# A change to a kernel

A Trainium2 kernel in raw Bass. Each change is traced through the code before it is run; then its result is given, and at the end why.

## The inputs

The reference program's inputs, by name, type and shape:

~~~text
x: float32 [128, 128, 384]
adj: float32 [128, 128, 128]
L0_gnn_Wq: float32 [384, 384]
L0_gnn_Wk: float32 [384, 384]
L0_gnn_Wv: float32 [384, 384]
L0_gnn_bv: float32 [384]
L0_gnn_Wo: float32 [384, 384]
L0_gnn_bo: float32 [384]
L1_gnn_Wq: float32 [384, 384]
L1_gnn_bq: float32 [384]
L1_gnn_Wk: float32 [384, 384]
L1_gnn_bk: float32 [384]
L1_gnn_Wv: float32 [384, 384]
L1_gnn_bv: float32 [384]
L1_gnn_beta: float32 []
~~~

## The kernel

This version passes the check below. Parts that the changes do not touch are left out, as marked.

~~~python
from contextlib import ExitStack
import concourse.bass as bass
from concourse import mybir
F32 = mybir.dt.float32
F32R = mybir.dt.float32r
ALU = mybir.AluOpType
ACT = mybir.ActivationFunctionType
AX_X = mybir.AxisListType.X
NG, N, D = 128, 128, 384
H, HD = 12, 32
P = 128
C = D // P
HC = H // C
NB = N // HD
PAIRS = NG // 2
G2 = 2 * N
EPS = 1e-5
MASKED = 9000000000000000.0
# ... lines 19 to 32 stand in the diff
BANK = {name: i % RING for i, name in enumerate(RING_USERS)}
class Pair:
    def __init__(self, r, off):
        self.r, self.off = r, off
        self.parity = off % 2
    def plus(self, d):
        return Pair(self.r, self.off + d)
    def index(self):
        return self.r + self.off
    def count(self, per_graph, g, plus):
        fixed = per_graph * (2 * self.off + g) + plus
        assert isinstance(self.r, int) or fixed > 0
        value = 2 * per_graph * self.r + fixed
        return max(value, 0) if isinstance(value, int) else value
    def loads(self, dmas):
        fixed = 16 * dmas * (self.off // 2 + 1)
        assert isinstance(self.r, int) or fixed > 0
        value = 8 * dmas * self.r + fixed
        return max(value, 0) if isinstance(value, int) else value
    def valid(self):
        return not isinstance(self.r, int) or 0 <= self.r + self.off < PAIRS
def is_peeled(r, off, n):
    return isinstance(r, int) and r + off == n
# ... lines 56 to 65 left out
def build(nc, x, adj, wts, bv0, bo0, bq1, bk1, bv1, beta, out):
    with ExitStack() as ctx:
        def sb(name, shape, dt=F32):
            return ctx.enter_context(nc.sbuf_tensor(name, shape, dt))
        def bank(name):
            return ctx.enter_context(nc.psum_tensor(name, [P, 512], F32))
        def sem(name):
            return ctx.enter_context(nc.semaphore(name))
        def sems(name, n=2):
            return [sem(f"{name}_{i}") for i in range(n)]
        NW, NS = 7, 2
        WV0, WQ0, WK0, WO0, WQ1, WK1, WV1 = range(NW)
        stage = sb("stage", [P, NS * C * D])
        w_stage = [stage[:, i * C * D:(i + 1) * C * D].rearrange("p (c o) -> p c o", c=C) for i in range(NS)]
        w_hi = [sb(f"w_hi{i}", [P, C, D], F32R) for i in range(NW)]
        w_lo = [sb(f"w_lo{i}", [P, C, D], F32R) for i in range(NW)]
        ident = sb("ident", [P, P])
        bv_row = [sb("bv0_row", [P, D]), sb("bv1_row", [P, D])]
        bo_row = sb("bo_row", [P, D])
        bqk1 = sb("bqk1", [P, 2, C])
# ... lines 86 to 101 stand in the diff
        neg_max = [sb(f"neg_max{l}", [P, H]) for l in range(2)]
        prob = [sb(f"prob{l}", [P, H, N]) for l in range(2)]
        row_sum = [sb(f"row_sum{l}", [P, H]) for l in range(2)]
        inv_sum0 = sb("inv_sum0", [P, H])
        inv_sum1 = [sb(f"inv_sum1_{g}", [P, H]) for g in range(2)]
        inv_raw0 = sb("inv_raw0", [P, H])
# ... lines 108 to 113 left out
        probT = [sb(f"prob{l}T", [P, NB, H, HD]) for l in range(2)]
        o0T_hi, o0T_lo = sb("o0T_hi", [P, C, N], F32R), sb("o0T_lo", [P, C, N], F32R)
        o1T = sb("o1T", [P, C, N])
        y = [sb(f"y{l}", [P, D]) for l in range(2)]
        stats = [sb(f"stats{l}", [P, 6]) for l in range(2)]
        mean_var = [sb(f"mean_var{l}", [P, 2]) for l in range(2)]
# ... lines 120 to 133 stand in the diff
        w_lo_done = sems("w_lo_done", NW)
# ... lines 135 to 141 stand in the diff
        pv_done = sems("pv_done")
        wo_done, ot_done = sem("wo_done"), sem("ot_done")
        xt_hi_done, x1t_hi_done, o0t_hi_done = sem("xt_hi_done"), sem("x1t_hi_done"), sem("o0t_hi_done")
        g_out = sems("g_out")
        exp_done = sems("exp_done")
        xt_lo_done, x1t_lo_done, o0t_lo_done = sem("xt_lo_done"), sem("x1t_lo_done"), sem("o0t_lo_done")
        v_out = sems("v_out")
        o1t_out = sem("o1t_out")
        neg_done = sems("neg_done")
        absmax_steps = sem("absmax_steps")
        fold_steps = sem("fold_steps")
        inv0_steps = sem("inv0_steps")
        flip_done = sems("flip_done")
        inv1_done = sem("inv1_done")
        y0_done, y1_att_done = sem("y0_done"), sem("y1_att_done")
        norm_stats = sems("norm_stats")
        x1_done, x2_done = sem("x1_done"), sem("x2_done")
        x_bo_done, bias0_done, bias1_steps = sem("x_bo_done"), sem("bias0_done"), sem("bias1_steps")
        rstd_steps = sems("rstd_steps")
        probn_done = sem("probn_done")
        y1_done = sem("y1_done")
        probT_loaded = sems("probT_loaded")
        block = ctx.enter_context(nc.Block())
        @block.sync
# ... lines 166 to 184 stand in the diff
                    for g in range(2):
                        sp.dma_start(adj1[:, g, :], adj[bass.ds(2 * q.index() + g, 1)].rearrange("g (j a) k -> a j (g k)", j=NB)
                                     ).then_inc(adj1_loaded, 16)
            def store(q, g):
                if q.valid():
                    sp.wait_ge(x2_done, q.count(1, g, 1))
                    sp.dma_start(out[bass.ds(2 * q.index() + g, 1)].rearrange("g (j a) d -> a j (g d)", j=NB), y[1][:]
                                 ).then_inc(stored, 16)
            def keep_x1(q):
                if q.valid():
                    b = q.parity
                    sp.wait_ge(x1_done, q.count(1, 1, 1))
                    sp.wait_ge(y1_done, q.plus(-2).count(1, 1, 1))
                    sp.dma_start(x1_late[b][:], x1[b][:]).then_inc(x1_kept[b], 16)
# ... lines 199 to 206 stand in the diff
            for layer, b_ in enumerate((bv0, bv1)):
                sp.dma_start(bv_row[layer][:], b_.partition_broadcast(P)).then_inc(bv_loaded, 16)
            load_adj0(Pair(0, 0))
# ... lines 210 to 217 stand in the diff
                             allow_slow_non_contiguous=True).then_inc(small_loaded, 16)
            for i in (WQ1, WK1, WV1):
                load_weights(i)
            def spread_probs(layer, q, g):
                if q.valid():
                    sp.wait_ge(flip_done[layer], q.count(1, g, 1))
                    sp.wait_ge(pv_done[layer], q.count(1, g, 1))
# ... lines 225 to 241 stand in the diff
        @block.tensor
        def _(pe):
            read = [(xt_lo_done, 0, 0, 0, 0)] * 4
            s_read = [(neg_done[0], 0, 0, 0, 0)] * HC
            def last_read(table, i, r):
                sem_, off, per, g, plus = table[i]
                return sem_, Pair(r, off).count(per, g, plus)
            def after_loop():
# ... lines 250 to 273 stand in the diff
                    pe.matmul(dst, a_hi(c), b_lo(c), start=False, stop=False)
                    mm = pe.matmul(dst, a_lo(c), b_hi(c), start=False, stop=(c == C - 1))
                return mm
            t_hi, t_lo = (xT_hi, x1T_hi), (xT_lo, x1T_lo)
            lo_done = (xt_lo_done, x1t_lo_done)
            def project_qk(layer, q, j, r):
                if q.valid():
                    name = f"g{layer}_{j}"
                    pe.wait_ge(*last_read(read, BANK[name], r))
                    read[BANK[name]] = (g_out[layer], q.off, 3, 0, j + 1)
                    pe.wait_ge(lo_done[layer], q.count(1, 1, 1))
                    wi = ((WQ0, WK0), (WQ1, WK1))[layer][j // C]
                    if is_peeled(r, q.off, 0):
                        pe.wait_ge(w_lo_done[wi], 1)
                    f = slice((j % C) * P, (j % C + 1) * P)
                    split_product(ring(name)[:, 0:G2], lambda c: w_hi[wi][:, c, f], lambda c: w_lo[wi][:, c, f],
                                  lambda c: t_hi[layer][:, c, :], lambda c: t_lo[layer][:, c, :]
                                  ).then_inc(g_done[layer], 1)
            def project_v(layer, q, g, r):
                if q.valid():
                    name = f"v{layer}_{g}"
                    pe.wait_ge(*last_read(read, BANK[name], r))
# ... lines 296 to 300 left out
                    split_product(ring(name)[:, 0:D], lambda c: t_hi[layer][:, c, m], lambda c: t_lo[layer][:, c, m],
                                  lambda c: w_hi[wi][:, c, :], lambda c: w_lo[wi][:, c, :]
                                  ).then_inc(v_done[layer], 1)
            def scores(layer, q, g, r):
                if q.valid():
                    pe.wait_ge(g_out[layer], q.count(3, 1, 3))
                    m = slice(g * N, (g + 1) * N)
                    for h in range(H):
                        c, j = divmod(h, HC)
                        if c == 0:
                            pe.wait_ge(*last_read(s_read, j, r))
                            s_read[j] = (neg_done[layer], q.off, H, g, C * (j + 1))
                        rows = slice(HD * j, HD * (j + 1))
                        mm = pe.matmul(s_bank[j][:, c * N:(c + 1) * N], qT[layer][q.parity][rows, c, m],
                                       kT[layer][q.parity][rows, c, m], start=True, stop=True)
                        if c == C - 1:
                            mm.then_inc(s_done[layer], 1)
            def attend(layer, q, g, r):
                if q.valid():
                    name = f"pv{layer}_{g}"
                    pe.wait_ge(*last_read(read, BANK[name], r))
                    read[BANK[name]] = ((o0t_lo_done, o1t_out)[layer], q.off, 1, g, 1)
                    pe.wait_ge(v_out[layer], q.count(1, g, 1))
                    pe.wait_ge(probT_loaded[layer], q.count(16 * NB, g, 16 * NB))
                    for c in range(C):
                        for j in range(HC):
                            f = slice(HD * (HC * c + j), HD * (HC * c + j + 1))
                            mm = pe.matmul(ring(name)[HD * j:HD * (j + 1), c * N:(c + 1) * N],
                                           v[layer][q.parity][:, g, f], probT[layer][:, :, HC * c + j, :],
                                           start=True, stop=True)
                    mm.then_inc(pv_done[layer], 1)
            def transpose_out1(q, g, r):
                if q.valid():
                    name = f"ot_{g}"
                    pe.wait_ge(*last_read(read, BANK[name], r))
                    read[BANK[name]] = (y1_att_done, q.off, 1, g, 1)
                    pe.wait_ge(o1t_out, q.count(1, g, 1))
                    for c in range(C):
                        mm = pe.transpose(ring(name)[:, c * P:(c + 1) * P], o1T[:, c, :], ident[:])
                    mm.then_inc(ot_done, 1)
            def project_out0(q, g, r):
                if q.valid():
                    name = f"wo_{g}"
                    pe.wait_ge(*last_read(read, BANK[name], r))
                    read[BANK[name]] = (y0_done, q.off, 1, g, 1)
                    pe.wait_ge(o0t_lo_done, q.count(1, g, 1))
                    if is_peeled(r, q.off, 0):
                        pe.wait_ge(w_lo_done[WO0], 1)
                    split_product(ring(name)[:, 0:D], lambda c: o0T_hi[:, c, :], lambda c: o0T_lo[:, c, :],
                                  lambda c: w_hi[WO0][:, c, :], lambda c: w_lo[WO0][:, c, :]
                                  ).then_inc(wo_done, 1)
            pe.wait_ge(ident_done, 2)
            def body(r, off):
# ... lines 354 to 361 stand in the diff
                project_qk(1, prev2, 4, r)
                scores(1, prev3, 1, r)
                project_qk(1, prev2, 5, r)
                project_out0(prev, 1, r)
                project_qk(0, nxt, 0, r)
                attend(1, prev3, 0, r)
                project_qk(0, nxt, 1, r)
# ... lines 369 to 383 stand in the diff
                project_qk(1, prev, 1, r)
                transpose_out1(prev3, 1, r)
                project_qk(1, prev, 2, r)
                project_v(1, prev, 0, r)
            iterations(pe, body, after_loop)
        @block.scalar
# ... lines 390 to 413 stand in the diff
                    act.wait_ge(wo_done, q.count(1, g, 0))
                    act.activation(o0T_hi[:], ring(f"pv0_{g}")[:, 0:D].rearrange("p (c n) -> p c n", c=C),
                                   ACT.Copy).then_inc(o0t_hi_done, 1)
            def qk_out(layer, q, j, r):
                if q.valid():
                    b, c = q.parity, j % C
                    if layer == 1 and is_peeled(r, q.off, 0):
                        act.wait_ge(const_done, 2)
                        act.wait_ge(small_loaded, 16 * 4)
                    act.wait_ge(g_done[layer], q.count(3, 0, j + 1))
                    act.wait_ge(s_done[layer], q.plus(-2).count(HC, 1, HC))
                    src = ring(f"g{layer}_{j}")[:, 0:G2]
                    if j >= C:
                        src = src.rearrange("p (g a j) -> p g a j", g=2, j=NB)
                        k_dst = kT[layer][b][:, c, :].rearrange("p (g j a) -> p g a j", g=2, j=NB)
                    if layer == 0:
                        dst = qT[0][b][:, c, :] if j < C else k_dst
                        ins = act.activation(dst, src, ACT.Copy, scale=SCALE0 if j < C else 1.0)
                    elif j < C:
                        ins = act.activation(qT[1][b][:, c, :], src, ACT.Identity, bias=bq1s[:, c:c + 1], scale=SCALE1)
                    else:
                        ins = act.activation(k_dst, src, ACT.Identity, bias=bqk1[:, 1, c:c + 1])
                    ins.then_inc(g_out[layer], 1)
            def out1T_out(q, g):
                if q.valid():
                    act.wait_ge(pv_done[1], q.count(1, g, 2))
                    act.wait_ge(ot_done, q.count(1, g, 0))
                    act.activation(o1T[:], ring(f"pv1_{g}")[:, 0:D].rearrange("p (c n) -> p c n", c=C), ACT.Copy
                                   ).then_inc(o1t_out, 1)
# ... lines 443 to 449 stand in the diff
            def norm_apply1(q, g):
                if q.valid():
                    act.wait_ge(rstd_steps[1], q.count(3, g, 3))
                    act.activation(y[1][:], y[1][:], ACT.Identity, bias=shift[1][:], scale=rstd[1][:]
                                   ).then_inc(x2_done, 1)
            def exps(layer, q, g, first, end):
                if q.valid():
                    if first == 0:
                        act.wait_ge(flip_done[layer], q.count(1, g, 0))
                        if layer == 1:
                            act.wait_ge(inv1_done, q.count(1, g, 0))
                    for i in range(first, end):
                        h = BANK_HEADS[i // C][i % C]
                        act.wait_ge(neg_done[layer], q.count(H, g, i + 1))
                        act.activation(prob[layer][:, h, :], neg_s[layer][:, h, :], ACT.Exp,
                                       bias=neg_max[layer][:, h:h + 1], scale=-1.0,
                                       accum_out=row_sum[layer][:, h:h + 1]).then_inc(exp_done[layer], 1)
            def body(r, off):
                n = Pair(r, off)
                nxt, prev, prev2, prev3 = n.plus(1), n.plus(-1), n.plus(-2), n.plus(-3)
# ... lines 470 to 489 left out
                exps(1, prev3, 1, 7, 9)
                qk_out(0, nxt, 1, r)
                exps(1, prev3, 1, 9, H)
                norm_apply0(prev, 1)
                qk_out(0, nxt, 2, r)
                if is_peeled(r, off, -1):
# ... lines 496 to 513 stand in the diff
                exps(1, prev2, 0, 9, H)
                norm_apply0(n, 0)
                qk_out(1, prev, 1, r)
                qk_out(1, prev, 2, r)
                if is_peeled(r, off, -1):
                    high_weights(WQ1)
# ... lines 520 to 523 left out
        def _(dve):
# ... lines 525 to 529 left out
            def add_residual0(q, g):
                if q.valid():
                    dve.wait_ge(wo_done, q.count(1, g, 1))
                    dve.wait_ge(x_bo_done, q.count(1, 1, 1))
                    dve.wait_ge(x1_done, q.count(1, g, 0))
# ... lines 535 to 544 left out
                dve.sem_inc(dve_passed, 1)
                dve.bn_aggr(mean_var[layer][:], stats[layer][:]).then_inc(norm_stats[layer], 1)
            def negate(layer, q, g, banks):
                if q.valid():
# ... lines 549 to 566 stand in the diff
                    if layer == 0:
                        dve.wait_ge(probn_done, q.count(C, g, C))
                    else:
                        dve.wait_ge(exp_done[1], q.count(H, g, H))
                        if is_peeled(q.r, q.off, 0):
                            dve.wait_ge(w_lo_done[WK1], 1)
                            dve.wait_ge(w_lo_done[WV1], 1)
                    dve.wait_ge(probT_loaded[layer], q.count(16 * NB, g, 0))
                    dve.transpose(flip[layer].rearrange("p (j h b) -> p h j b", j=NB, h=H),
                                  prob[layer][:].rearrange("p h (j a) -> p h j a", j=NB)
                                  ).then_inc(flip_done[layer], 1)
            def low_part(dst, name, hi, hi_done, done, q, g):
# ... lines 579 to 596 stand in the diff
                    low_part(o0T_lo[:], f"pv0_{g}", o0T_hi[:], o0t_hi_done, o0t_lo_done, q, g)
            def abs_max(q, g):
                if q.valid():
                    dve.wait_ge(fold_steps, q.count(2, g, 2))
                    dve.wait_ge(inv0_steps, q.count(2, g, 0))
                    dve.tensor_reduce(sum_neg0[:], fold_b, AX_X, ALU.add).then_inc(absmax_steps, 1)
                    dve.wait_ge(absmax_steps, q.count(2, g, 1))
                    dve.scalar_tensor_tensor(out=abs_max0[:], in0=neg_max[0][:], scalar=-1.0, in1=sum_neg0[:],
                                             op0=ALU.mult, op1=ALU.max).then_inc(absmax_steps, 1)
            def inverse_sums1(q, g):
                if q.valid():
                    dve.wait_ge(exp_done[1], q.count(H, g, H))
                    dve.wait_ge(y1_att_done, q.plus(-1).count(1, g, 1))
                    dve.reciprocal(inv_sum1[g][:], row_sum[1][:]).then_inc(inv1_done, 1)
            def attention_out1(q, g):
                if q.valid():
                    dve.wait_ge(ot_done, q.count(1, g, 1))
                    dve.wait_ge(inv1_done, q.count(1, g, 1))
                    dve.wait_ge(stored, q.count(16, g, 0))
                    dve.tensor_tensor(y[1][:].rearrange("p (h e) -> p h e", h=H),
                                      ring(f"ot_{g}")[:, 0:D].rearrange("p (h e) -> p h e", h=H),
                                      inv_sum1[g][:].unsqueeze(2).to_broadcast([P, H, HD]), ALU.mult
                                      ).then_inc(y1_att_done, 1)
            def values_out(layer, q, g):
                if q.valid():
                    if is_peeled(q.r, q.off, 0):
                        dve.wait_ge(bv_loaded, 16 * 2)
                    dve.wait_ge(v_done[layer], q.count(1, g, 1))
                    dve.wait_ge(pv_done[layer], q.plus(-2).count(1, g, 2))
                    dve.tensor_tensor(v[layer][q.parity][:, g, :], ring(f"v{layer}_{g}")[:, 0:D], bv_row[layer][:],
                                      ALU.add).then_inc(v_out[layer], 1)
            def inverse_sums0(q, g):
                if q.valid():
                    dve.wait_ge(exp_done[0], q.count(H, g, H))
                    dve.reciprocal(inv_raw0[:], row_sum[0][:]).then_inc(inv0_steps, 1)
                    dve.wait_ge(absmax_steps, q.count(2, g, 2))
                    dve.wait_ge(probn_done, q.count(C, g, 0))
                    dve.wait_ge(inv0_steps, q.count(2, g, 1))
                    dve.scalar_tensor_tensor(out=inv_sum0[:], in0=abs_max0[:], scalar=0.0, in1=inv_raw0[:],
                                             op0=ALU.is_gt, op1=ALU.mult).then_inc(inv0_steps, 1)
# ... lines 637 to 639 left out
                    norm_stats_of(1, q, g)
            def body(r, off):
                n = Pair(r, off)
                nxt, prev, prev2, prev3, prev4 = (n.plus(d) for d in (1, -1, -2, -3, -4))
# ... lines 644 to 651 stand in the diff
                norm_input1(prev4, 1)
                low_o0T(prev, 1)
                abs_max(n, 0)
                inverse_sums0(n, 0)
                negate(1, prev3, 1, (0, 1, 2, 3))
# ... lines 657 to 669 stand in the diff
                abs_max(n, 1)
                inverse_sums0(n, 1)
                negate(1, prev2, 0, (0, 1, 2, 3))
# ... lines 673 to 681 stand in the diff
        def _(pool):
            for layer in range(2):
                pool.sem_inc(pv_done[layer], 1)
            pool.memset(neg_half[:], -0.5).then_inc(const_done, 1)
            pool.memset(ident[:], 0.0).then_inc(ident_done, 1)
# ... lines 687 to 694 left out
            def inverse_std(layer, q, g):
                if q.valid():
                    pool.wait_ge(norm_stats[layer], q.count(2, g, 2))
                    pool.wait_ge((x1_done, x2_done)[layer], q.count(1, g, 0))
# ... lines 699 to 707 left out
                    pool.tensor_scalar(shift[layer][:], mean_var[layer][:, 0:1], rstd[layer][:], -1.0,
                                       ALU.mult, ALU.mult).then_inc(rstd_steps[layer], 1)
            def residual0(q, r):
                if q.valid():
                    b = q.parity
# ... lines 713 to 746 stand in the diff
                    pool.wait_ge(probT_loaded[0], q.count(16 * NB, g, 0))
                    pool.tensor_tensor(fold_a, neg_s[0][:, :, 0:N // 2], neg_s[0][:, :, N // 2:N], ALU.add
                                       ).then_inc(fold_steps, 1)
                    pool.wait_ge(fold_steps, q.count(2, g, 1))
                    pool.tensor_tensor(fold_b, fold_a[:, :, 0:N // 4], fold_a[:, :, N // 4:N // 2], ALU.add
                                       ).then_inc(fold_steps, 1)
            def residual1(q, g):
                if q.valid():
                    pool.wait_ge(y1_att_done, q.count(1, g, 1))
                    pool.wait_ge(x1_kept[q.parity], q.loads(1))
# ... lines 757 to 766 left out
            def body(r, off):
                n = Pair(r, off)
                nxt, prev, prev2 = n.plus(1), n.plus(-1), n.plus(-2)
                if is_peeled(r, off, 0):
                    pool.wait_ge(small_loaded, 16 * 4)
                    pool.tensor_scalar(bq1s[:], bqk1[:, 0, :], SCALE1, None, ALU.mult).then_inc(const_done, 1)
# ... lines 773 to 788 stand in the diff
                inverse_std(0, n, 0)
                if is_peeled(r, off, -1):
# ... lines 791 to 796 stand in the diff
_VECTORS = ["L0_gnn_bv", "L0_gnn_bo", "L1_gnn_bq", "L1_gnn_bk", "L1_gnn_bv", "L1_gnn_beta"]
def kernel(**inputs):
    import numpy as _np
    import concourse.bacc as _bacc
# ... lines 801 to 808 left out
    x, adj = dram("x", inputs["x"]), dram("adj", inputs["adj"])
    wts = [dram(w, inputs[w].T if w.startswith("L0") else inputs[w]) for w in _WEIGHTS]
# ... lines 811 to 815 left out
~~~

## The check

Each version is built for the chip and then run in the instruction-level simulator with its race detector on. The run must end, and the outputs must be finite and agree with the reference within bounds. A version can fail by a data race, a semaphore race, a deadlock, NaN or inf, wrong values, a read of memory that it has not written, or a refusal by the build. The simulator fills memory that was never written with NaN and refuses most reads of bytes that still belong to an earlier tile.

## Change 1, to the kernel above

~~~diff
--- before.py
+++ after.py
@@ -19,14 +19,14 @@
 SCALE0 = float(D) ** -0.5
 SCALE1 = float(HD) ** -0.5
 BIG = 3.0e38
-FIRST, LAST = -1, PAIRS + 3
+FIRST, LAST = -2, PAIRS + 3
 LOOP_FROM = 7
 LOOP_N = PAIRS - 3 - LOOP_FROM
 assert LOOP_N % 2 == 0
 BANK_HEADS = [[b, b + HC, b + 2 * HC] for b in range(HC)]
-RING_USERS = (["xt0", "xt1", "v1_1", "g1_3", "pv0_1", "g1_4", "g1_5", "wo_1",
-               "g0_0", "pv1_0", "g0_1", "ot_0", "g0_2", "v0_0", "x1t0", "x1t1"]
-              + ["g0_3", "v0_1", "pv0_0", "g1_0", "g0_4", "wo_0", "g0_5", "pv1_1",
+RING_USERS = (["v1_1", "g1_3", "pv0_1", "g1_4", "g1_5", "wo_1",
+               "g0_0", "pv1_0", "g0_1", "ot_0", "g0_2", "v0_0"]
+              + ["g0_3", "v0_1", "pv0_0", "g0_4", "g1_0", "wo_0", "g0_5", "pv1_1",
                  "g1_1", "ot_1", "g1_2", "v1_0"])
 RING = 4
 assert len(RING_USERS) % RING == 0
@@ -86,16 +86,18 @@
         bq1s = sb("bq1s", [P, C])
         beta_col = sb("beta_col", [P, 1])
         neg_half = sb("neg_half", [P, 1])
-        x_in = [sb(f"x_in{b}", [P, 2, D]) for b in range(2)]
+        x_in = sb("x_in", [P, 2, D])
         x_bo = [sb(f"x_bo{b}", [P, 2, D]) for b in range(2)]
-        adj0 = [sb(f"adj0_{b}", [P, 2, N]) for b in range(2)]
+        adj0 = sb("adj0", [P, 2, N])
         adj1 = sb("adj1", [P, 2, N])
-        bias = [[sb(f"bias{l}_{b}", [P, 2, N]) for b in range(2)] for l in range(2)]
+        bias = [sb(f"bias{l}", [P, 2, N]) for l in range(2)]
         qT = [[sb(f"q{l}T_{b}", [P, C, G2]) for b in range(2)] for l in range(2)]
         kT = [[sb(f"k{l}T_{b}", [P, C, G2]) for b in range(2)] for l in range(2)]
         v = [[sb(f"v{l}_{b}", [P, 2, D]) for b in range(2)] for l in range(2)]
         x1 = [sb(f"x1_{b}", [P, 2, D]) for b in range(2)]
         x1_late = [sb(f"x1_late{b}", [P, 2, D]) for b in range(2)]
+        flip_x = sb("flip_x", [P, NB, C, 2, HD])
+        spread_x = sb("spread_x", [P, NB, C, 2, HD])
         xT_hi, xT_lo = sb("xT_hi", [P, C, G2], F32R), sb("xT_lo", [P, C, G2], F32R)
         x1T_hi, x1T_lo = sb("x1T_hi", [P, C, G2], F32R), sb("x1T_lo", [P, C, G2], F32R)
         neg_s = [sb(f"neg_s{l}", [P, H, N]) for l in range(2)]
@@ -120,14 +122,14 @@
         var_eps = [sb(f"var_eps{l}", [P, 1]) for l in range(2)]
         rstd = [sb(f"rstd{l}", [P, 1]) for l in range(2)]
         shift = [sb(f"shift{l}", [P, 1]) for l in range(2)]
-        mask1 = sb("mask1", [P, 2, N])
+        mask1 = sb("mask1", [P, N])
         s_bank = [bank(f"s_bank{i}") for i in range(HC)]
         r_bank = [bank(f"r_bank{i}") for i in range(RING)]
         def ring(name):
             return r_bank[BANK[name]]
         w_loaded = sems("w_loaded", NW)
         bv_loaded, small_loaded = sem("bv_loaded"), sem("small_loaded")
-        x_loaded, adj0_loaded, adj1_loaded = sems("x_loaded"), sems("adj0_loaded"), sem("adj1_loaded")
+        x_loaded, adj0_loaded, adj1_loaded = sem("x_loaded"), sem("adj0_loaded"), sem("adj1_loaded")
         x1_kept = sems("x1_kept")
         stored = sem("stored")
         w_hi_done = sem("w_hi_done")
@@ -135,7 +137,8 @@
         const_done = sem("const_done")
         ident_done = sem("ident_done")
         dve_passed, pool_passed = sem("dve_passed"), sem("pool_passed")
-        xt_done, x1t_done = sem("xt_done"), sem("x1t_done")
+        xflip_done, x1flip_done = sem("xflip_done"), sem("x1flip_done")
+        xt_loaded, x1t_loaded = sem("xt_loaded"), sem("x1t_loaded")
         g_done = sems("g_done")
         v_done = sems("v_done")
         s_done = sems("s_done")
@@ -166,19 +169,17 @@
         def _(sp):
             def load_x(q):
                 if q.valid():
-                    b = q.parity
-                    sp.wait_ge(xt_done, q.plus(-2).count(1, 1, 1))
-                    sp.wait_ge(x_bo_done, q.plus(-2).count(1, 1, 1))
+                    sp.wait_ge(xflip_done, q.plus(-1).count(1, 1, 1))
+                    sp.wait_ge(x_bo_done, q.plus(-1).count(1, 1, 1))
                     for g in range(2):
-                        sp.dma_start(x_in[b][:, g, :], x[bass.ds(2 * q.index() + g, 1)].rearrange("g (j a) d -> a j (g d)", j=NB)
-                                     ).then_inc(x_loaded[b], 16)
+                        sp.dma_start(x_in[:, g, :], x[bass.ds(2 * q.index() + g, 1)].rearrange("g (j a) d -> a j (g d)", j=NB)
+                                     ).then_inc(x_loaded, 16)
             def load_adj0(q):
                 if q.valid():
-                    b = q.parity
-                    sp.wait_ge(bias0_done, q.plus(-2).count(1, 1, 1))
+                    sp.wait_ge(bias0_done, q.plus(-1).count(1, 1, 1))
                     for g in range(2):
-                        sp.dma_start(adj0[b][:, g, :], adj[bass.ds(2 * q.index() + g, 1)].rearrange("g (j a) k -> a j (g k)", j=NB)
-                                     ).then_inc(adj0_loaded[b], 16)
+                        sp.dma_start(adj0[:, g, :], adj[bass.ds(2 * q.index() + g, 1)].rearrange("g (j a) k -> a j (g k)", j=NB)
+                                     ).then_inc(adj0_loaded, 16)
             def load_adj1(q):
                 if q.valid():
                     sp.wait_ge(bias1_steps, q.count(3, 0, 0))
@@ -199,8 +200,11 @@
             def load_weights(i):
                 if i >= NS:
                     sp.wait_ge(w_lo_done[i - NS], 1)
-                sp.dma_start(w_stage[i % NS], wts[i].rearrange("(c p) o -> p c o", p=P)
-                             ).then_inc(w_loaded[i], 16)
+                for c in range(C):
+                    rows = wts[i][c * P:(c + 1) * P, :]
+                    if i != WO0:
+                        rows = rows.rearrange("(j a) o -> a j o", j=NB)
+                    sp.dma_start(w_stage[i % NS][:, c, :], rows).then_inc(w_loaded[i], 16)
             load_x(Pair(0, 0))
             load_weights(WV0)
             load_weights(WQ0)
@@ -210,8 +214,6 @@
             load_weights(WK0)
             sp.dma_start(bo_row[:], bo0.partition_broadcast(P)).then_inc(small_loaded, 16)
             load_weights(WO0)
-            load_x(Pair(0, 1))
-            load_adj0(Pair(0, 1))
             sp.dma_start(beta_col[:], beta.partition_broadcast(P)).then_inc(small_loaded, 16)
             for j, b_ in enumerate((bq1, bk1)):
                 sp.dma_start(bqk1[:, j, :], b_.rearrange("(c p) -> p c", p=P),
@@ -225,17 +227,27 @@
                     for i in range(NB):
                         sp.dma_start(probT[layer][:, i, :, :].rearrange("p h b -> p (h b)"),
                                      flip[layer][HD * i:HD * (i + 1), :]).then_inc(probT_loaded[layer], 16)
+            def spread_rows(flipped, loaded, q):
+                if q.valid():
+                    sp.wait_ge(flipped, q.count(1, 1, 1))
+                    for i in range(NB):
+                        sp.dma_start(spread_x[:, i, :, :, :].rearrange("p c g b -> p (c g b)"),
+                                     flip_x[HD * i:HD * (i + 1), :, :, :, :].rearrange("p j c g b -> p (j c g b)")
+                                     ).then_inc(loaded, 16)
             def body(r, off):
                 n = Pair(r, off)
+                load_adj1(n.plus(-2))
                 store(n.plus(-4), 1)
                 keep_x1(n.plus(-2))
                 spread_probs(0, n, 0)
+                spread_rows(x1flip_done, x1t_loaded, n.plus(-1))
                 spread_probs(1, n.plus(-3), 1)
-                load_x(n.plus(3))
-                load_adj0(n.plus(3))
-                load_adj1(n.plus(-1))
+                if not is_peeled(r, off, -2):
+                    load_x(n.plus(2))
+                    load_adj0(n.plus(2))
                 store(n.plus(-3), 0)
                 spread_probs(0, n, 1)
+                spread_rows(xflip_done, xt_loaded, n.plus(2))
                 spread_probs(1, n.plus(-2), 0)
             iterations(sp, body)
             sp.wait_ge(stored, 16 * NG)
@@ -250,24 +262,6 @@
                 for table in (read, s_read):
                     for i, (sem_, off, per, g, plus) in enumerate(table):
                         table[i] = (sem_, off - 2, per, g, plus)
-            def transpose_x(q, g, r):
-                if q.valid():
-                    pe.wait_ge(*last_read(read, BANK[f"xt{g}"], r))
-                    read[BANK[f"xt{g}"]] = (xt_lo_done, q.off, 1, g, 1)
-                    pe.wait_ge(x_loaded[q.parity], q.loads(2))
-                    for c in range(C):
-                        mm = pe.transpose(ring(f"xt{g}")[:, c * P:(c + 1) * P],
-                                          x_in[q.parity][:, g, c * P:(c + 1) * P], ident[:])
-                    mm.then_inc(xt_done, 1)
-            def transpose_x1(q, g, r):
-                if q.valid():
-                    pe.wait_ge(*last_read(read, BANK[f"x1t{g}"], r))
-                    read[BANK[f"x1t{g}"]] = (x1t_lo_done, q.off, 1, g, 1)
-                    pe.wait_ge(x1_done, q.count(1, g, 1))
-                    for c in range(C):
-                        mm = pe.transpose(ring(f"x1t{g}")[:, c * P:(c + 1) * P],
-                                          x1[q.parity][:, g, c * P:(c + 1) * P], ident[:])
-                    mm.then_inc(x1t_done, 1)
             def split_product(dst, a_hi, a_lo, b_hi, b_lo):
                 for c in range(C):
                     pe.matmul(dst, a_hi(c), b_hi(c), start=(c == 0), stop=False)
@@ -354,8 +348,6 @@
                 n = Pair(r, off)
                 nxt, prev, prev2, prev3 = n.plus(1), n.plus(-1), n.plus(-2), n.plus(-3)
                 scores(0, n, 0, r)
-                transpose_x(nxt, 0, r)
-                transpose_x(nxt, 1, r)
                 project_v(1, prev2, 1, r)
                 project_qk(1, prev2, 3, r)
                 attend(0, prev, 1, r)
@@ -369,15 +361,13 @@
                 transpose_out1(prev3, 0, r)
                 project_qk(0, nxt, 2, r)
                 project_v(0, nxt, 0, r)
-                transpose_x1(prev, 0, r)
-                transpose_x1(prev, 1, r)
                 scores(0, n, 1, r)
                 project_qk(0, nxt, 3, r)
                 project_v(0, nxt, 1, r)
                 attend(0, n, 0, r)
+                project_qk(0, nxt, 4, r)
+                scores(1, prev2, 0, r)
                 project_qk(1, prev, 0, r)
-                scores(1, prev2, 0, r)
-                project_qk(0, nxt, 4, r)
                 project_out0(n, 0, r)
                 project_qk(0, nxt, 5, r)
                 attend(1, prev3, 1, r)
@@ -390,24 +380,21 @@
         def _(act):
             def high_weights(*which):
                 for i in which:
-                    act.wait_ge(w_loaded[i], 16)
+                    act.wait_ge(w_loaded[i], 16 * C)
                     act.activation(w_hi[i][:], w_stage[i % NS], ACT.Copy).then_inc(w_hi_done, 1)
+            def high_rows(dst, loaded, layer, done, q, g):
+                if q.valid():
+                    act.wait_ge(loaded, q.count(16 * NB // 2, 1, 16 * NB // 2))
+                    if g == 0:
+                        act.wait_ge(g_done[layer], q.count(3, 0, 0))
+                        act.wait_ge(v_done[layer], q.count(1, 0, 0))
+                    act.activation(dst[:, :, g * N:(g + 1) * N].rearrange("p c (i b) -> p c i b", i=NB),
+                                   spread_x[:, :, :, g, :].rearrange("p i c b -> p c i b"), ACT.Copy
+                                   ).then_inc(done, 1)
             def high_xT(q, g):
-                if q.valid():
-                    act.wait_ge(xt_done, q.count(1, g, 1))
-                    if g == 0:
-                        act.wait_ge(v_done[0], q.count(1, 0, 0))
-                    act.activation(xT_hi[:, :, g * N:(g + 1) * N],
-                                   ring(f"xt{g}")[:, 0:D].rearrange("p (c n) -> p c n", c=C), ACT.Copy
-                                   ).then_inc(xt_hi_done, 1)
+                high_rows(xT_hi, xt_loaded, 0, xt_hi_done, q, g)
             def high_x1T(q, g):
-                if q.valid():
-                    act.wait_ge(x1t_done, q.count(1, g, 1))
-                    if g == 0:
-                        act.wait_ge(v_done[1], q.count(1, 0, 0))
-                    act.activation(x1T_hi[:, :, g * N:(g + 1) * N],
-                                   ring(f"x1t{g}")[:, 0:D].rearrange("p (c n) -> p c n", c=C), ACT.Copy
-                                   ).then_inc(x1t_hi_done, 1)
+                high_rows(x1T_hi, x1t_loaded, 1, x1t_hi_done, q, g)
             def high_o0T(q, g):
                 if q.valid():
                     act.wait_ge(pv_done[0], q.count(1, g, 2))
@@ -443,7 +430,7 @@
             def norm_apply0(q, g):
                 if q.valid():
                     act.wait_ge(rstd_steps[0], q.count(3, g, 3))
-                    act.wait_ge(x1t_done, q.plus(-2).count(1, g, 1))
+                    act.wait_ge(x1flip_done, q.plus(-2).count(1, g, 1))
                     act.wait_ge(x1_kept[q.parity], q.plus(-2).loads(1))
                     act.activation(x1[q.parity][:, g, :], y[0][:], ACT.Identity, bias=shift[0][:], scale=rstd[0][:]
                                    ).then_inc(x1_done, 1)
@@ -496,18 +483,19 @@
                     high_weights(WO0)
                 if is_peeled(r, off, 0):
                     high_weights(WK1)
+                exps(0, n, 1, 0, 2)
+                qk_out(0, nxt, 3, r)
+                exps(0, n, 1, 2, 6)
                 high_x1T(prev, 0)
                 high_x1T(prev, 1)
-                exps(0, n, 1, 0, 2)
-                qk_out(0, nxt, 3, r)
-                exps(0, n, 1, 2, 9)
+                exps(0, n, 1, 6, 9)
                 high_o0T(n, 0)
                 exps(0, n, 1, 9, 11)
-                qk_out(1, prev, 0, r)
+                qk_out(0, nxt, 4, r)
                 exps(0, n, 1, 11, H)
                 norm_apply1(prev3, 0)
                 exps(1, prev2, 0, 0, 2)
-                qk_out(0, nxt, 4, r)
+                qk_out(1, prev, 0, r)
                 exps(1, prev2, 0, 2, 9)
                 qk_out(0, nxt, 5, r)
                 out1T_out(prev3, 1)
@@ -549,18 +537,18 @@
                     for b in banks:
                         if b == 0:
                             if layer == 0:
-                                dve.wait_ge(bias0_done, q.count(1, 1, 1))
+                                dve.wait_ge(bias0_done, q.count(1, g, 1))
                                 dve.wait_ge(absmax_steps, q.count(2, g, 0))
                                 dve.wait_ge(fold_steps, q.count(2, g, 0))
                             else:
-                                dve.wait_ge(bias1_steps, q.count(3, 1, 3))
+                                dve.wait_ge(bias1_steps, q.count(3, g, 3))
                             dve.wait_ge(exp_done[layer], q.count(H, g, 0))
                         dve.wait_ge(s_done[layer], q.count(HC, g, b + 1))
                         dve.sem_inc(dve_passed, 1)
                         for h in BANK_HEADS[b]:
                             dve.tensor_tensor_reduce(neg_s[layer][:, h, :],
                                                      s_bank[b][:, (h // HC) * N:(h // HC + 1) * N],
-                                                     bias[layer][q.parity][:, g, :], -1.0, BIG, ALU.add, ALU.min,
+                                                     bias[layer][:, g, :], -1.0, BIG, ALU.add, ALU.min,
                                                      neg_max[layer][:, h:h + 1]).then_inc(neg_done[layer], 1)
             def flip_probs(layer, q, g):
                 if q.valid():
@@ -579,18 +567,31 @@
                 dve.wait_ge(hi_done, q.count(1, g, 1))
                 dve.tensor_tensor(dst, ring(name)[:, 0:D].rearrange("p (c n) -> p c n", c=C), hi.bitcast(F32),
                                   ALU.subtract).then_inc(done, 1)
-            def low_xT(q, g):
+            def flip_rows(src, done, q, g):
+                dve.transpose(flip_x[:, :, :, g, :].rearrange("p j c b -> p c j b"),
+                              src.rearrange("p (c j a) -> p c j a", c=C, j=NB)).then_inc(done, 1)
+            def flip_xT(q, g):
                 if q.valid():
                     if g == 0:
-                        dve.wait_ge(v_done[0], q.count(1, 0, 0))
-                    m = slice(g * N, (g + 1) * N)
-                    low_part(xT_lo[:, :, m], f"xt{g}", xT_hi[:, :, m], xt_hi_done, xt_lo_done, q, g)
-            def low_x1T(q, g):
+                        if q.plus(-3).valid():
+                            dve.wait_ge(x1t_hi_done, q.plus(-3).count(1, 1, 1))
+                            dve.wait_ge(x1t_lo_done, q.plus(-3).count(1, 1, 1))
+                        else:
+                            dve.wait_ge(xt_hi_done, q.plus(-1).count(1, 1, 1))
+                            dve.wait_ge(xt_lo_done, q.plus(-1).count(1, 1, 1))
+                        dve.wait_ge(x_loaded, q.count(16, 1, 16))
+                    flip_rows(x_in[:, g, :], xflip_done, q, g)
+            def flip_x1T(q, g):
                 if q.valid():
                     if g == 0:
-                        dve.wait_ge(v_done[1], q.count(1, 0, 0))
-                    m = slice(g * N, (g + 1) * N)
-                    low_part(x1T_lo[:, :, m], f"x1t{g}", x1T_hi[:, :, m], x1t_hi_done, x1t_lo_done, q, g)
+                        if q.plus(2).valid():
+                            dve.wait_ge(xt_hi_done, q.plus(2).count(1, 1, 1))
+                            dve.wait_ge(xt_lo_done, q.plus(2).count(1, 1, 1))
+                        else:
+                            dve.wait_ge(x1t_hi_done, q.plus(-1).count(1, 1, 1))
+                            dve.wait_ge(x1t_lo_done, q.plus(-1).count(1, 1, 1))
+                    dve.wait_ge(x1_done, q.count(1, g, 1))
+                    flip_rows(x1[q.parity][:, g, :], x1flip_done, q, g)
             def low_o0T(q, g):
                 if q.valid():
                     dve.wait_ge(wo_done, q.count(1, g, 0))
@@ -644,8 +645,6 @@
                 if is_peeled(r, off, -1):
                     low_weights(WV0, WQ0)
                 negate(0, n, 0, (0, 1, 2, 3))
-                low_xT(nxt, 0)
-                low_xT(nxt, 1)
                 if is_peeled(r, off, -1):
                     low_weights(WK0)
                 values_out(1, prev2, 1)
@@ -657,13 +656,13 @@
                 add_residual0(prev, 1)
                 norm_input0(prev, 1)
                 flip_probs(0, n, 0)
+                attention_out1(prev3, 0)
+                flip_x1T(prev, 0)
                 inverse_sums1(prev3, 1)
                 flip_probs(1, prev3, 1)
-                attention_out1(prev3, 0)
+                flip_x1T(prev, 1)
                 values_out(0, nxt, 0)
                 negate(0, n, 1, (0, 1, 2, 3))
-                low_x1T(prev, 0)
-                low_x1T(prev, 1)
                 norm_input1(prev3, 0)
                 values_out(0, nxt, 1)
                 low_o0T(n, 0)
@@ -673,9 +672,11 @@
                 add_residual0(n, 0)
                 norm_input0(n, 0)
                 flip_probs(0, n, 1)
+                flip_xT(nxt.plus(1), 0)
+                flip_xT(nxt.plus(1), 1)
+                attention_out1(prev3, 1)
                 inverse_sums1(prev2, 0)
                 flip_probs(1, prev2, 0)
-                attention_out1(prev3, 1)
                 values_out(1, prev, 0)
             iterations(dve, body)
         @block.gpsimd
@@ -713,34 +714,41 @@
                     if is_peeled(r, q.off, 0):
                         pool.wait_ge(small_loaded, 16 * 4)
                         pool.wait_ge(const_done, 1)
-                    pool.wait_ge(x_loaded[b], q.loads(2))
+                    pool.wait_ge(x_loaded, q.count(16, 1, 16))
                     pool.wait_ge(y0_done, q.plus(-2).count(1, 1, 1))
                     for g in range(2):
-                        pool.tensor_tensor(x_bo[b][:, g, :], x_in[b][:, g, :], bo_row[:], ALU.add
+                        pool.tensor_tensor(x_bo[b][:, g, :], x_in[:, g, :], bo_row[:], ALU.add
                                            ).then_inc(x_bo_done, 1)
-            def make_bias0(q):
-                if q.valid():
-                    b = q.parity
-                    pool.wait_ge(adj0_loaded[b], q.loads(2))
-                    pool.wait_ge(neg_done[0], q.plus(-2).count(H, 1, H))
-                    for g in range(2):
-                        pool.tensor_tensor(bias[0][b][:, g, :], adj0[b][:, g, :], adj0[b][:, g, :], ALU.add
-                                           ).then_inc(bias0_done, 1)
-            def make_bias1(q):
-                if q.valid():
-                    b = q.parity
+            def make_bias0(q, g):
+                if q.valid():
+                    pool.wait_ge(adj0_loaded, q.count(16, 1, 16))
+                    pool.wait_ge(neg_done[0], q.plus(-1).count(H, g, H))
+                    pool.tensor_tensor(bias[0][:, g, :], adj0[:, g, :], adj0[:, g, :], ALU.add
+                                       ).then_inc(bias0_done, 1)
+            def make_bias1(q, g):
+                if q.valid():
                     pool.wait_ge(adj1_loaded, q.count(16, 1, 16))
-                    pool.wait_ge(neg_done[1], q.plus(-2).count(H, 1, H))
+                    pool.wait_ge(neg_done[1], q.plus(-1).count(H, g, H))
+                    pool.wait_ge(bias1_steps, q.count(3, g, 0))
                     pool.sem_inc(pool_passed, 1)
-                    for g in range(2):
-                        pool.tensor_scalar(mask1[:, g, :], adj1[:, g, :], 0.0, -MASKED, ALU.is_le, ALU.mult
-                                           ).then_inc(bias1_steps, 1)
-                    for g in range(2):
-                        pool.tensor_scalar(adj1[:, g, :], adj1[:, g, :], 0.0, beta_col[:], ALU.max, ALU.mult
-                                           ).then_inc(bias1_steps, 1)
-                    pool.wait_ge(bias1_steps, q.count(3, 0, 4))
-                    for g in range(2):
-                        pool.tensor_tensor(bias[1][b][:, g, :], adj1[:, g, :], mask1[:, g, :], ALU.add).then_inc(bias1_steps, 1)
+                    pool.tensor_scalar(mask1[:], adj1[:, g, :], 0.0, -MASKED, ALU.is_le, ALU.mult
+                                       ).then_inc(bias1_steps, 1)
+                    pool.tensor_scalar(adj1[:, g, :], adj1[:, g, :], 0.0, beta_col[:], ALU.max, ALU.mult
+                                       ).then_inc(bias1_steps, 1)
+                    pool.wait_ge(bias1_steps, q.count(3, g, 2))
+                    pool.tensor_tensor(bias[1][:, g, :], adj1[:, g, :], mask1[:], ALU.add).then_inc(bias1_steps, 1)
+            def low_rows(dst, hi, hi_done, done, q, g):
+                if q.valid():
+                    m = slice(g * N, (g + 1) * N)
+                    pool.wait_ge(hi_done, q.count(1, g, 1))
+                    pool.tensor_tensor(dst[:, :, m].rearrange("p c (i b) -> p c i b", i=NB),
+                                       spread_x[:, :, :, g, :].rearrange("p i c b -> p c i b"),
+                                       hi[:, :, m].bitcast(F32).rearrange("p c (i b) -> p c i b", i=NB), ALU.subtract
+                                       ).then_inc(done, 1)
+            def low_xT(q, g):
+                low_rows(xT_lo, xT_hi, xt_hi_done, xt_lo_done, q, g)
+            def low_x1T(q, g):
+                low_rows(x1T_lo, x1T_hi, x1t_hi_done, x1t_lo_done, q, g)
             def fold_scores0(q, g):
                 if q.valid():
                     pool.wait_ge(neg_done[0], q.count(H, g, H))
@@ -773,16 +781,21 @@
                 prev3, prev4 = n.plus(-3), n.plus(-4)
                 fold_scores0(n, 0)
                 inverse_std(1, prev4, 1)
+                low_xT(nxt, 0)
+                low_xT(nxt, 1)
                 normalise0(n, 0)
                 inverse_std(0, prev, 1)
-                make_bias1(prev2)
                 if is_peeled(r, off, -1):
                     low_weights(WO0)
                 if is_peeled(r, off, 0):
                     low_weights(WK1)
                 residual1(prev3, 0)
+                make_bias1(prev2, 0)
                 residual0(nxt, r)
-                make_bias0(nxt)
+                make_bias0(nxt, 0)
+                low_x1T(prev, 0)
+                low_x1T(prev, 1)
+                make_bias0(nxt, 1)
                 fold_scores0(n, 1)
                 inverse_std(1, prev3, 0)
                 normalise0(n, 1)
@@ -791,6 +804,7 @@
                     low_weights(WQ1)
                 if is_peeled(r, off, 0):
                     low_weights(WV1)
+                make_bias1(prev2, 1)
                 residual1(prev3, 1)
             iterations(pool, body)
 _WEIGHTS = ["L0_gnn_Wv", "L0_gnn_Wq", "L0_gnn_Wk", "L0_gnn_Wo", "L1_gnn_Wq", "L1_gnn_Wk", "L1_gnn_Wv"]
~~~

### Trace

**Step 1. Hunks in order.**
- Header: `FIRST` goes from -1 to -2. `RING_USERS` loses `xt0, xt1, x1t0, x1t1`, and `g0_4` and `g1_0` swap.
- SBUF: `x_in`, `adj0` and `bias[l]` become single buffers, `mask1` shrinks, and `flip_x` and `spread_x` are new.
- Semaphores: `x_loaded` and `adj0_loaded` become single. `xt_done, x1t_done` become `xflip_done, x1flip_done, xt_loaded, x1t_loaded`.
- SP loads: `load_x` and `load_adj0` wait on one pair back. Weights load in three DMAs, with rows permuted except for `WO0`.
- SP body: `spread_rows` is added, the preamble loads of pair 1 go, and body loads move from n+3 to n+2. `load_adj1` moves to the head with n-2.
- PE: both PE transposes go, and `project_qk(0, nxt, 4)` moves ahead of `project_qk(1, prev, 0)`.
- ACT: `high_rows` reads `spread_x`, `high_weights` waits for 48, and call positions move.
- DVE: `low_xT` and `low_x1T` are replaced by `flip_xT` and `flip_x1T`. `negate` waits per graph and reads the single bias.
- Pool: biases are made per graph, and `low_rows` is added, called before `low_weights(WO0)`.

**Step 2. Ring and space.** The list now has 12 + 12 = 24 names, so `len(RING_USERS) % RING == 0` holds. The PE body calls run v1_1, g1_3, pv0_1, g1_4, g1_5, wo_1, g0_0, pv1_0, g0_1, ot_0, g0_2, v0_0, g0_3, v0_1, pv0_0, g0_4, g1_0, wo_0, g0_5, pv1_1, g1_1, ot_1, g1_2, v1_0, which is the list's order. Per partition, space freed is 3072 (`x_in`) + 1024 (`adj0`) + 2048 (`bias`) + 512 (`mask1`) = 6656 bytes. Added is 2 × 768 × 4 = 6144. SBUF does not grow.

**Step 3. Does the new transpose put features where the weights expect them?** The DVE transposes 32×32 blocks only, as the Trainium skill says on its VectorE page. So `flip_x[32i+a, j, c, g, b]` holds x from partition 32i+b, feature 128c+32j+a. The spread copies 32 × 768 elements into 128 × 192, so partition 4a+j of `spread_x[:, i]` gets block j of source partition 32i+a. Contraction partition 4a+j of chunk c is therefore feature 128c+32j+a. `rows.rearrange("(j a) o -> a j o", j=NB)` places weight row 32j+a of that chunk at 4a+j, which agrees. `WO0` multiplies `o0T`, whose order did not change, and it is exempted. Token columns come out as 32i+b, the partition order that the PE transpose also gave. The values are right.

**Step 4. Are `flip_x` and `spread_x` safe as shared buffers?** In body n the DVE does `flip_x1T(n-1)`, then `flip_xT(n+2)`. `flip_xT(q)` waits for `x1t_hi_done` and `x1t_lo_done` of q-3 = n-1, the previous user. `flip_x1T(q)` waits for `xt_hi_done` and `xt_lo_done` of q+2, flipped one body earlier. Those readers had waited for the spread to land, so `flip_x` is free too. At q = 0 the branch waits for pair -1, a value of 0. `xt_loaded` needs `count(32, 1, 32)` = 64(q+1), and a spread adds 4 × 16 = 64. Steady-state reuse is ordered.

**Step 5. Single load buffers.** `x_loaded` is awaited at 32(q+1) from two DMAs, and the next load waits for both readers, `xflip_done` and `x_bo_done`. `adj0` is guarded by `bias0_done`. `bias1_steps` reaches 6 per pair: with g = 0 the add waits for 6q+2, and g = 1 starts at 6q+3. `mask1` reuse is covered by `pool.wait_ge(bias1_steps, q.count(3, g, 0))`. These agree.

**Step 6. `xT_hi` overwritten while the PE reads it?** `high_rows` at g = 0 waits for `g_done` at 6q and `v_done` at 2q, so all earlier products have completed, and the low part follows its `hi_done`. This is ordered. Operands are legal: Pool reads `spread_x` and `xT_hi` in SBUF, and no PSUM is involved.

**Step 7. Startup: who lets SP reach its first `spread_rows`?** SP's queue holds, before `iterations(sp, body)`, the preamble ending in `for i in (WQ1, WK1, WV1): load_weights(i)`. With `NS = 2`, `sp.wait_ge(w_lo_done[i - NS], 1)` makes:
- WK0 (2) wait for WV0 (0);
- WO0 (3) wait for WQ0 (1);
- WQ1 (4) wait for WK0 (2);
- WK1 (5) wait for WO0 (3);
- WV1 (6) wait for WQ1 (4).

The spread of pair 0 is in body n = -2, after all of these. In the version before, the PE made x's transpose and SP's body was not needed for it. Now `xt_loaded` has no other increment than `spread_rows`.

**Step 8. Who produces `w_lo_done[WO0]`?** The printed call is on Pool in body -1:
`low_xT(nxt, 0)`, `low_xT(nxt, 1)`, `normalise0(n, 0)`, `inverse_std(0, prev, 1)`, then `low_weights(WO0)`.
At n = -1, nxt is pair 0, which is valid. `low_rows` executes `pool.wait_ge(hi_done, q.count(1, g, 1))`, that is `xt_hi_done >= 1`. Its producer on ACT first executes `act.wait_ge(loaded, ...)`, that is `xt_loaded >= 64`. That value needs SP's body -2.

The chain closes: SP waits at WK1 for `w_lo_done[WO0]`; Pool waits before WO0 for `xt_hi_done`; ACT waits for `xt_loaded`; SP has not issued the spread.

**Step 9. Could ACT or another engine break it?** The body of `low_weights` is left out, but its WO0 call is printed only on Pool; the DVE's printed calls in body -1 are `low_weights(WV0, WQ0)` and `low_weights(WK0)`. Even a WO0 call elsewhere would need the high part: ACT's `high_weights(WO0)` is printed after `qk_out(0, nxt, 1, r)` and `qk_out(0, nxt, 2, r)`. At n = -1 those wait for `g_done[0]` of pair 0, which the PE gives only after `pe.wait_ge(lo_done[layer], q.count(1, 1, 1))`, that is `xt_lo_done >= 2`. This also needs the spread, so there are two independent closings of the same cycle. The guard `is_peeled(r, off, -1)` keeps both calls in body -1, so body -2 does not supply WO0.

**Step 10. How far does SP get?** `load_x(Pair(0, 0))`, WV0 and WQ0 load freely. WK0 and WO0 follow if the DVE's low parts of WV0 and WQ0 run. At the latest SP stops at WK1. Nothing in `flip_xT(Pair 0)` is blocked: it waits for `x_loaded >= 32`, so `xflip_done` reaches 2, but SP never arrives to act on it. Because the semaphores only rise, no schedule avoids the cycle.

**Step 11. Weighing.** The layout algebra, shared-buffer reuse, ring order and counts all hold. The startup cycle through SP's preamble is certain on every schedule and comes before any score or output is formed. No earlier race or unwritten read was found in the few loads and flips that do run. The forecast is that the run hangs, with SP waiting on `w_lo_done[WO0]` before loading WK1, ACT waiting on `xt_loaded`, and Pool waiting on `xt_hi_done`.

Verdict before the run: it deadlocks (chance of passing: 4 in 100).

### Result

The version deadlocked.

~~~text
DeadlockException: Deadlock detected!
simulate(): machine quiescent with 9 timeline(s) still parked — deadlock:
  Core 0: ACT waits for SP, SP waits for DVE, DVE waits for ACT.
  The program has branches, so an instruction said to be still to come may never run.
  Core 0: ACT is stuck at I-5030 (EventSemaphore, just before kernel.py:391): xt_loaded (Sem129) is 0 and must be >= 64. SP I-92 (DMACopy, kernel.py:234) would add 16, but comes 9 instructions after I-80, where SP is stuck; 47 more instructions would add to it.
  Core 0: SP is stuck at I-80 (DMACopy, kernel.py:207): w_lo_done_2 (Sem118) is 0 and must be >= 1. DVE I-7460 (TensorTensor, kernel.py:516) would add 1, but DVE is stuck at it.
  Core 0: DVE is stuck at I-7460 (TensorTensor, kernel.py:516): w_hi_done (Sem115) is 2 and must be >= 3. ACT I-5035 (Activation, kernel.py:384) would add 1, but comes 3 instructions after I-5030, where ACT is stuck; 4 more instructions would add to it.
  Core 0: PE is stuck at I-846 (EventSemaphore, just before kernel.py:267): xt_lo_done (Sem148) is 0 and must be >= 2. PL I-10101 (TensorTensor, kernel.py:744) would add 1, but PL is stuck at it; 23 more instructions would add to it.
  Core 0: PL is stuck at I-10101 (TensorTensor, kernel.py:744): xt_hi_done (Sem141) is 0 and must be >= 1. ACT I-5031 (Activation, kernel.py:391) would add 1, but co
~~~

## Trying a fix

Steps 7 and 8 found the startup cycle, but it closes one weight earlier than they say. SP is parked at I-80, where `load_weights(WQ1)` waits for `w_lo_done[WK0]` (`w_lo_done_2`, 0 of 1). DVE, which makes WK0's low part, needs `w_hi_done` at 3 and sees 2. ACT would supply the third, but first waits in `high_rows` for `xt_loaded` at 64. Only SP's `spread_rows` raises that, in body -2, behind the preamble's weight loop. Pool and PE wait downstream; Pool's line is cut. The change made x's transpose depend on SP and left the loop in front. The repair here is to issue pair 0's spread before WQ1, and equally before WK1 and WV1. Moving the whole loop behind that spread keeps `stage` reuse guarded.

~~~diff
--- before.py
+++ after.py
@@ -219,6 +219,4 @@
                 sp.dma_start(bqk1[:, j, :], b_.rearrange("(c p) -> p c", p=P),
                              allow_slow_non_contiguous=True).then_inc(small_loaded, 16)
-            for i in (WQ1, WK1, WV1):
-                load_weights(i)
             def spread_probs(layer, q, g):
                 if q.valid():
@@ -249,4 +247,7 @@
                 spread_probs(0, n, 1)
                 spread_rows(xflip_done, xt_loaded, n.plus(2))
+                if is_peeled(r, off, -2):
+                    for i in (WQ1, WK1, WV1):
+                        load_weights(i)
                 spread_probs(1, n.plus(-2), 0)
             iterations(sp, body)
~~~

Pair 0's spread now needs only `xflip_done` at 2, so ACT can reach WK0. The later loads wait for low parts of WK0, WO0 and WQ1, all made in body -1 from pair 0's data, while SP loads pair 1 afterwards. No count or space changes. The main risk is a hidden fault in later bodies or the left-out ACT order; the printed waits traced through bodies 0 and 1 show no second cycle. Chance of passing: 82 in 100.

The patched version passed the check.

The pass confirms that moving the three loads behind pair 0's spread cures the deadlock, in the simulator; the patched version was not run on a chip. It gives up no part of the change, and only the order of SP's queue moved.

"needs only `xflip_done` at 2" is too narrow: the preamble's WK0 and WO0 loads still wait ahead for `w_lo_done[WV0]` and `w_lo_done[WQ0]`. "from pair 0's data" is false: low parts come from staged weights. That ACT then reaches WK0 rested on the message, which puts I-5035 3 instructions after ACT's wait; the call itself is in left-out lines.

## Why change 1 failed

The rule comes from the code and the message: a queue's later instruction cannot release its own earlier wait. The Trainium skill's DMA page adds that semaphore waits sit on the issuing sequencer. Before the change, the PE transposed `x_in` directly after `x_loaded`, which the preamble fed, so the same weight waits were harmless. A chip would hang too (not run).

The trace in hindsight. Step 7 decided it: pair 0's spread stands behind SP's weight preamble.

Step 8's "SP waits at WK1 for `w_lo_done[WO0]`" is false, since SP stops one load earlier. Step 11 repeats it in "SP waiting on `w_lo_done[WO0]` before loading WK1". The WO0 cycle is real in the code but is never reached. Step 10's "At the latest SP stops at WK1" holds as a bound.

The counts 6656, 6144, 64(q+1), 6q and 2q recompute correctly. ACT's `high_weights(WK0)` call is left out, so the nearer link needed the message. The failing run stopped too early to test the reuse of steps 4 to 6. The patched version ran through it and passed, in agreement with those steps and with the layout of step 3.

To carry over. When a step moves to another queue, as here from the PE to SP, list every wait already ahead of it on that queue and check that none needs, directly or through other engines, the data it delivers.
